# Third-tile expert loads moved from the GpSimd queue to the sync queue, with the projection-weight split done in pieces and the second half of the residual sums added later

A Trainium2 kernel in raw Bass, reviewed for correctness before it was run.

## The reference

~~~python
import numpy as np
import jax
import jax.numpy as jnp
def _softmax(x, axis=-1):
    return jax.nn.softmax(x, axis=axis)
def _gelu(x):
    return jax.nn.gelu(x, approximate=True)
def _silu(x):
    return jax.nn.silu(x)
def _sigmoid(x):
    return jax.nn.sigmoid(x)
def _layernorm(x, axis=-1, eps=1e-05):
    m = jnp.mean(x, axis=axis, keepdims=True)
    v = jnp.var(x, axis=axis, keepdims=True)
    return (x - m) / jnp.sqrt(v + eps)
def _scatter_add(tgt, idx, src, axis=0):
    return tgt.at[idx].add(src)
def _segment_sum(src, seg, n):
    return jax.ops.segment_sum(src, seg, n)
kernel_name = 'mk_hybrid_d1_jaxref_r8_a47c65'
def setup_inputs(seed: int=0):
    np.random.seed(seed)
    _w = jnp.asarray
    def _L0_attn_a_setup():
        import jax, jax.numpy as jnp
        import numpy as np
        B, S, H = (4, 256, 256)
        key = jax.random.key(seed)
        k1, k2, k3 = jax.random.split(key, 3)
        xav_qkv = float(np.sqrt(6.0 / (H + 3 * H)))
        xav_out = float(np.sqrt(6.0 / (H + H)))
        return {'hidden_states': jax.random.normal(k1, (B, S, H), dtype=jnp.float32), 'w_qkv': jax.random.uniform(k2, (3 * H, H), minval=-xav_qkv, maxval=xav_qkv, dtype=jnp.float32), 'b_qkv': jnp.zeros((3 * H,), dtype=jnp.float32), 'w_out': jax.random.uniform(k3, (H, H), minval=-xav_out, maxval=xav_out, dtype=jnp.float32), 'b_out': jnp.zeros((H,), dtype=jnp.float32)}
    _L0_attn_a_in = _L0_attn_a_setup()
    def _L0_attn_b_setup():
        import jax, jax.numpy as jnp
        import numpy as np
        ROPE_BASE = 10000.0
        ROPE_SCALE = 1.0
        ATTN_SCALE = 0.08838834764831845
        WINDOW = 128
        EPS = 1e-06
        def rms_norm(x, scale):
            var = jnp.mean(jnp.square(x), axis=-1, keepdims=True)
            return x * jax.lax.rsqrt(var + EPS) * scale
        def apply_rope(x, positions):
            H = x.shape[-1]
            frac = jnp.arange(0, H, 2, dtype=jnp.float32) / H
            timescale = ROPE_BASE ** frac
            sinusoid = positions[..., None].astype(jnp.float32) / timescale
            sinusoid = sinusoid / ROPE_SCALE
            sin = jnp.sin(sinusoid)[:, :, None, :]
            cos = jnp.cos(sinusoid)[:, :, None, :]
            x1, x2 = jnp.split(x, 2, axis=-1)
            return jnp.concatenate([x1 * cos - x2 * sin, x2 * cos + x1 * sin], axis=-1).astype(x.dtype)
        key = jax.random.key(seed)
        ks = jax.random.split(key, 4)
        B, T, D, N, K, H = (1, 512, 256, 16, 8, 128)
        return {'x': jax.random.normal(ks[0], (B, T, D), jnp.float32), 'q_kernel': jax.random.normal(ks[1], (N, D, H), jnp.float32) * D ** (-0.5), 'kv_kernel': jax.random.normal(ks[2], (2, K, D, H), jnp.float32) * D ** (-0.5), 'out_kernel': jax.random.normal(ks[3], (N, H, D), jnp.float32) * (N * H) ** (-0.5), 'q_norm_scale': jnp.ones((H,), jnp.float32), 'k_norm_scale': jnp.ones((H,), jnp.float32)}
    _L0_attn_b_in = _L0_attn_b_setup()
    def _L0_ffn_setup():
        import jax, jax.numpy as jnp
        import numpy as np
        TOP_K = 6
        CAP_FACTOR = 2
        def _moe_block(x2d, wg_router, w_gate, w_up, w_down, ws_gate, ws_up, ws_down):
            T, D = x2d.shape
            E = wg_router.shape[0]
            scores = jax.nn.softmax(x2d @ wg_router.T, axis=-1)
            topk_w, topk_idx = jax.lax.top_k(scores, TOP_K)
            topk_w = topk_w / (jnp.sum(topk_w, axis=-1, keepdims=True) + 1e-20)
            flat_idx = topk_idx.reshape(-1)
            oh = jax.nn.one_hot(flat_idx, E, dtype=jnp.int32)
            pos = jnp.cumsum(oh, axis=0) - 1
            pos_in_e = jnp.take_along_axis(pos, flat_idx[:, None], axis=1)[:, 0]
            C = CAP_FACTOR * (T * TOP_K // E)
            valid = pos_in_e < C
            safe_pos = jnp.where(valid, pos_in_e, 0)
            tok_id = jnp.repeat(jnp.arange(T), TOP_K)
            vmask = valid[:, None].astype(x2d.dtype)
            x_rep = x2d[tok_id] * vmask
            xe = jnp.zeros((E, C, D), x2d.dtype).at[flat_idx, safe_pos].add(x_rep)
            g = jnp.einsum('ecd,edf->ecf', xe, w_gate)
            u = jnp.einsum('ecd,edf->ecf', xe, w_up)
            ye = jnp.einsum('ecf,efd->ecd', jax.nn.silu(g) * u, w_down)
            y_tok = ye[flat_idx, safe_pos] * vmask
            y = jnp.sum(y_tok.reshape(T, TOP_K, D) * topk_w[..., None], axis=1)
            sh = jax.nn.silu(x2d @ ws_gate) * (x2d @ ws_up) @ ws_down
            return y + sh
        key = jax.random.key(seed)
        ks = jax.random.split(key, 9)
        B, S, D, F, E = (1, 256, 256, 176, 32)
        FS = F * 2
        s = 0.02
        return {'hidden_states': jax.random.normal(ks[0], (B, S, D), jnp.float32), 'wg_router': jax.random.normal(ks[1], (E, D), jnp.float32) * s, 'w_gate': jax.random.normal(ks[2], (E, D, F), jnp.float32) * s, 'w_up': jax.random.normal(ks[3], (E, D, F), jnp.float32) * s, 'w_down': jax.random.normal(ks[4], (E, F, D), jnp.float32) * s, 'ws_gate': jax.random.normal(ks[5], (D, FS), jnp.float32) * s, 'ws_up': jax.random.normal(ks[6], (D, FS), jnp.float32) * s, 'ws_down': jax.random.normal(ks[7], (FS, D), jnp.float32) * s}
    _L0_ffn_in = _L0_ffn_setup()
    _d = {'L0_attn_a_hidden_states': _L0_attn_a_in['hidden_states'], 'L0_attn_a_w_qkv': _L0_attn_a_in['w_qkv'], 'L0_attn_a_b_qkv': _L0_attn_a_in['b_qkv'], 'L0_attn_a_w_out': _L0_attn_a_in['w_out'], 'L0_attn_a_b_out': _L0_attn_a_in['b_out'], 'L0_attn_b_q_kernel': _L0_attn_b_in['q_kernel'], 'L0_attn_b_kv_kernel': _L0_attn_b_in['kv_kernel'], 'L0_attn_b_out_kernel': _L0_attn_b_in['out_kernel'], 'L0_attn_b_q_norm_scale': _L0_attn_b_in['q_norm_scale'], 'L0_attn_b_k_norm_scale': _L0_attn_b_in['k_norm_scale'], 'L0_ffn_wg_router': _L0_ffn_in['wg_router'], 'L0_ffn_w_gate': _L0_ffn_in['w_gate'], 'L0_ffn_w_up': _L0_ffn_in['w_up'], 'L0_ffn_w_down': _L0_ffn_in['w_down'], 'L0_ffn_ws_gate': _L0_ffn_in['ws_gate'], 'L0_ffn_ws_up': _L0_ffn_in['ws_up'], 'L0_ffn_ws_down': _L0_ffn_in['ws_down']}
    _x0 = _d['L0_attn_a_hidden_states']
    _d['L0_attn_a_hidden_states'] = jax.random.normal(jax.random.fold_in(jax.random.key(seed), 1), (2, 512, 256), dtype=_x0.dtype)
    del _x0
    return _d
def reference(L0_attn_a_hidden_states, L0_attn_a_w_qkv, L0_attn_a_b_qkv, L0_attn_a_w_out, L0_attn_a_b_out, L0_attn_b_q_kernel, L0_attn_b_kv_kernel, L0_attn_b_out_kernel, L0_attn_b_q_norm_scale, L0_attn_b_k_norm_scale, L0_ffn_wg_router, L0_ffn_w_gate, L0_ffn_w_up, L0_ffn_w_down, L0_ffn_ws_gate, L0_ffn_ws_up, L0_ffn_ws_down):
    def _L0_attn_a_ref(hidden_states, w_qkv, b_qkv, w_out, b_out):
        import jax, jax.numpy as jnp
        import numpy as np
        B, S, H = (4, 256, 256)
        Bc, Sc, Hc = hidden_states.shape
        scaling = jnp.sqrt(jnp.asarray(Hc, hidden_states.dtype))
        qkv = jnp.einsum('bsh,oh->bso', hidden_states, w_qkv) + b_qkv
        q, k, v = jnp.split(qkv, 3, axis=-1)
        scores = jnp.einsum('bqh,bkh->bqk', q, k) / scaling
        probs = jax.nn.softmax(scores, axis=-1)
        context = jnp.einsum('bqk,bkh->bqh', probs, v)
        out = jnp.einsum('bsh,oh->bso', context, w_out) + b_out
        return out
    def _L0_attn_b_ref(x, q_kernel, kv_kernel, out_kernel, q_norm_scale, k_norm_scale):
        import jax, jax.numpy as jnp
        import numpy as np
        ROPE_BASE = 10000.0
        ROPE_SCALE = 1.0
        ATTN_SCALE = 0.08838834764831845
        WINDOW = 128
        EPS = 1e-06
        def rms_norm(x, scale):
            var = jnp.mean(jnp.square(x), axis=-1, keepdims=True)
            return x * jax.lax.rsqrt(var + EPS) * scale
        def apply_rope(x, positions):
            H = x.shape[-1]
            frac = jnp.arange(0, H, 2, dtype=jnp.float32) / H
            timescale = ROPE_BASE ** frac
            sinusoid = positions[..., None].astype(jnp.float32) / timescale
            sinusoid = sinusoid / ROPE_SCALE
            sin = jnp.sin(sinusoid)[:, :, None, :]
            cos = jnp.cos(sinusoid)[:, :, None, :]
            x1, x2 = jnp.split(x, 2, axis=-1)
            return jnp.concatenate([x1 * cos - x2 * sin, x2 * cos + x1 * sin], axis=-1).astype(x.dtype)
        B, T, D = x.shape
        N, _, H = q_kernel.shape
        K = kv_kernel.shape[1]
        G = N // K
        q = jnp.einsum('btd,ndh->btnh', x, q_kernel)
        kv = jnp.einsum('bsd,ckdh->cbskh', x, kv_kernel)
        k, v = (kv[0], kv[1])
        q = rms_norm(q, q_norm_scale)
        k = rms_norm(k, k_norm_scale)
        positions = jnp.broadcast_to(jnp.arange(T)[None, :], (B, T))
        q = apply_rope(q, positions)
        k = apply_rope(k, positions)
        i = jnp.arange(T)[:, None]
        j = jnp.arange(T)[None, :]
        mask = (j <= i) & (i - j < WINDOW)
        qg = q.reshape(B, T, K, G, H)
        logits = jnp.einsum('btkgh,bskh->bkgts', qg * ATTN_SCALE, k)
        logits = jnp.where(mask[None, None, None], logits, jnp.finfo(logits.dtype).min)
        probs = jax.nn.softmax(logits, axis=-1)
        enc = jnp.einsum('bkgts,bskh->btkgh', probs, v).reshape(B, T, N, H)
        return jnp.einsum('btnh,nhd->btd', enc, out_kernel)
    def _L0_ffn_ref(hidden_states, wg_router, w_gate, w_up, w_down, ws_gate, ws_up, ws_down):
        import jax, jax.numpy as jnp
        import numpy as np
        TOP_K = 6
        CAP_FACTOR = 2
        def _moe_block(x2d, wg_router, w_gate, w_up, w_down, ws_gate, ws_up, ws_down):
            T, D = x2d.shape
            E = wg_router.shape[0]
            scores = jax.nn.softmax(x2d @ wg_router.T, axis=-1)
            topk_w, topk_idx = jax.lax.top_k(scores, TOP_K)
            topk_w = topk_w / (jnp.sum(topk_w, axis=-1, keepdims=True) + 1e-20)
            flat_idx = topk_idx.reshape(-1)
            oh = jax.nn.one_hot(flat_idx, E, dtype=jnp.int32)
            pos = jnp.cumsum(oh, axis=0) - 1
            pos_in_e = jnp.take_along_axis(pos, flat_idx[:, None], axis=1)[:, 0]
            C = CAP_FACTOR * (T * TOP_K // E)
            valid = pos_in_e < C
            safe_pos = jnp.where(valid, pos_in_e, 0)
            tok_id = jnp.repeat(jnp.arange(T), TOP_K)
            vmask = valid[:, None].astype(x2d.dtype)
            x_rep = x2d[tok_id] * vmask
            xe = jnp.zeros((E, C, D), x2d.dtype).at[flat_idx, safe_pos].add(x_rep)
            g = jnp.einsum('ecd,edf->ecf', xe, w_gate)
            u = jnp.einsum('ecd,edf->ecf', xe, w_up)
            ye = jnp.einsum('ecf,efd->ecd', jax.nn.silu(g) * u, w_down)
            y_tok = ye[flat_idx, safe_pos] * vmask
            y = jnp.sum(y_tok.reshape(T, TOP_K, D) * topk_w[..., None], axis=1)
            sh = jax.nn.silu(x2d @ ws_gate) * (x2d @ ws_up) @ ws_down
            return y + sh
        B, S, D = hidden_states.shape
        x2d = hidden_states.reshape(-1, D)
        out = _moe_block(x2d, wg_router, w_gate, w_up, w_down, ws_gate, ws_up, ws_down)
        return out.reshape(B, S, D)
    x = L0_attn_a_hidden_states
    x = x + _L0_attn_a_ref(_layernorm(x, axis=-1), L0_attn_a_w_qkv, L0_attn_a_b_qkv, L0_attn_a_w_out, L0_attn_a_b_out)
    x = x + _L0_ffn_ref(_layernorm(x, axis=-1), L0_ffn_wg_router, L0_ffn_w_gate, L0_ffn_w_up, L0_ffn_w_down, L0_ffn_ws_gate, L0_ffn_ws_up, L0_ffn_ws_down)
    x = x + _L0_attn_b_ref(_layernorm(x, axis=-1), L0_attn_b_q_kernel, L0_attn_b_kv_kernel, L0_attn_b_out_kernel, L0_attn_b_q_norm_scale, L0_attn_b_k_norm_scale)
    x = x + _L0_ffn_ref(_layernorm(x, axis=-1), L0_ffn_wg_router, L0_ffn_w_gate, L0_ffn_w_up, L0_ffn_w_down, L0_ffn_ws_gate, L0_ffn_ws_up, L0_ffn_ws_down)
    return x
_drawn_inputs = setup_inputs
def setup_inputs(seed=0):
    import zlib
    import numpy as np
    out = dict(_drawn_inputs(seed))
    spreads = {'L0_attn_a_b_qkv': (0.0, 0.1),
     'L0_attn_a_b_out': (0.0, 0.1),
     'L0_attn_b_q_norm_scale': (1.0, 0.57),
     'L0_attn_b_k_norm_scale': (1.0, 0.6)}
    factors = {'L0_ffn_wg_router': 5.714,
     'L0_ffn_w_gate': 5.085,
     'L0_ffn_w_up': 5.002,
     'L0_ffn_w_down': 5.002}
    for name, (base, spread) in spreads.items():
        noise = np.random.default_rng([zlib.crc32(name.encode()), seed]).standard_normal(out[name].shape)
        drawn = base * np.exp(spread * noise) if base else spread * noise
        out[name] = jnp.asarray(drawn.astype(out[name].dtype))
    for name, factor in factors.items():
        out[name] = (out[name] * factor).astype(out[name].dtype)
    return out
~~~

## The kernel before

This version passed the check below.

Parts that the change does not touch are left out, as marked.

~~~python
from contextlib import ExitStack
import concourse.bass as bass
import numpy as np
from concourse import mybir
ALU = mybir.AluOpType
ACT = mybir.ActivationFunctionType
F32 = mybir.dt.float32
F32R = mybir.dt.float32r
BF16 = mybir.dt.bfloat16
I32 = mybir.dt.int32
U16 = mybir.dt.uint16
U32 = mybir.dt.uint32
X = mybir.AxisListType.X
P = 128
D = 256
DC = D // P
TOK = 1024
TILES = TOK // P
BATCHES = 2
BT = TILES // BATCHES
SEQ = BT * P
E = 32
TOP_K = 6
F_EXP = 176
F_SH = 352
CAP = 2 * (TOK * TOP_K // E)
SLOTS = E * CAP
ST = 2
MAIN = ST * P
assert CAP == MAIN + P
MOST_FULL = min(E, (TOK * TOP_K) // (MAIN + 1))
ROW = 320
ID = D + E
SPARE = ST * P
ZERO = 3072
CLEARED = 16 * (SLOTS * ROW // P // ZERO + 2 * 3)
ROUNDS = (MOST_FULL + 7) // 8
F_HALF = F_EXP // 2
GU = 2 * F_EXP
EW = DC * GU + 2 * D
SHT = (F_SH + P - 1) // P
SW = 3 * D
LOGITS, PICKS, GATES, PLACES = range(1, 5)
FULL = 1 + BATCHES * PLACES
NOWHERE = 1.0e6
SCORE_BANKS = (0, 1, 4, 5)
NQ = 16
NKV = 8
HD = 128
WINDOW = 128
assert WINDOW == P
QKV_B = (NQ + 2 * NKV) * HD
WB = QKV_B - 4 * HD
CH = 4
K_CHUNKS = NKV // CH
Q_CHUNKS = NQ // CH
CHUNKS = 2 * K_CHUNKS + Q_CHUNKS
T_ORDER = [2, 3, 0, 1, 4, 5]
PLACE = [0, 1, 2, 3, 2, 3]
T_STEP = [3, 4, 4, 5, 6, 7]
SCALE_B = 0.08838834764831845
EPS_LN = 1e-5
EPS_RMS = 1e-6
MASKED = -1e30
OVER = 21504
STEPS_RSQRT = 12
STEPS_LN = 2 * BT + STEPS_RSQRT
STEPS_B = BATCHES * STEPS_LN + TILES * (2 * STEPS_RSQRT + 1) + 3 * NKV * TILES
RSQRT_MAGIC = float(0x5F3759DF)
# ... lines 70 to 77 left out
def program(nc, x_in, w_qkv_a, b_qkv_a, w_out_a, b_out_a, w_qkv_b, w_out_b, q_scale, k_scale, w_router,
            w_shared, w_gate_up, w_down, identity_in, before_in, rope_in, mask_in, slot_rows, expert_out, out):
    with ExitStack() as ctx:
        token_rows = nc.dram_tensor("token_rows", (SLOTS, ROW), F32, kind="Internal").ap()
        sums_0 = [t[0:TOK + SPARE, :] for t in (slot_rows, expert_out)]
        sums_1 = [nc.dram_tensor(f"sums_{k}", (TOK + SPARE, D), F32, kind="Internal").ap()
                  for k in ("even", "odd")]
        def sb(name, shape, dt=F32):
            return ctx.enter_context(nc.sbuf_tensor(name, shape, dt))
        def sem(name):
            return ctx.enter_context(nc.semaphore(name))
# ... lines 89 to 177 left out
        bank = [ctx.enter_context(nc.psum_tensor(f"bank{k}", [P, 512], F32)) for k in range(8)]
# ... lines 179 to 197 left out
        EACH = dict(g_mm=2 * SHT, u_mm=2 * SHT, silu=2 * SHT, hid=2 * SHT, hhi=2 * SHT, hlo=2 * SHT, d_mm=2 * SHT,
# ... lines 199 to 248 left out
        def xn_tile(i):
            return (i + BT) % TILES
        def transpose_rows(into, place, c, done):
            for i in range(BT):
                last = nc.tensor.transpose(into[:, i * P:(i + 1) * P], xn[:, place + i, c * P:(c + 1) * P],
                                           identity[:, :])
            last.then_inc(done, 1)
        def matmul3(out, hi, lo, rhs_hi, rhs_lo, start, stop):
            nc.tensor.matmul(out, hi, rhs_lo, start=start, stop=False)
# ... lines 258 to 275 left out
        assert at <= DC * WB
        def shared_loads(sp, s, first=0, end=SHT):
            for j in range(first, end):
                if j >= 2:
                    sp.wait_ge(s["whi"], j - 1)
                    sp.wait_ge(s["wlo"], j - 1)
                sp.dma_start(raw[:, j % 2, 0:SW], w_shared[j]).then_inc((s["raw0"], s["raw1"])[j % 2], 16)
        rows_of = token_rows.rearrange("(e r) d -> e r d", r=CAP)
        def expert_traffic(sp, layer, sums):
            s = f[layer]
            ins = (s["in0"], s["in1"])
            row_view = rows_of[:, 0:MAIN, :].rearrange("e (p m) d -> e p (m d)", m=ST)
            def gate_up(e, par, early=False):
                if early:
                    sp.wait_ge(s["wlo"], e + 2)
                else:
                    sp.wait_ge(s["ewlo"], e - 1)
                sp.dma_start(raw[:, 1 - par, 0:DC * GU],
                             w_gate_up[bass.ds(e, 1)].rearrange("o p n -> p (o n)")) \
                    .then_inc((s["raw1"], s["raw0"])[par], 16)
            def down(e, par, early=False):
                if not early:
                    sp.wait_ge(s["edlo"], e - 1)
                sp.dma_start(raw[0:F_HALF, 1 - par, DC * GU:EW],
                             w_down[bass.ds(e, 1)].rearrange("o p n -> p (o n)")) \
                    .then_inc((s["dn0"], s["dn1"])[par], 16)
            def rows(e, par, early=False):
                if not early:
                    sp.wait_ge(s["t_mm"], e - 1)
                    sp.wait_ge(s["taken"], e - 1)
                sp.dma_start(rows_in[:, par].rearrange("p m d -> p (m d)"),
                             row_view[bass.ds(e, 1)].rearrange("o p n -> p (o n)")).then_inc(ins[par], 16)
            for e in range(2):
                gate_up(e, e, early=True)
                down(e, e, early=True)
            sp.wait_ge(sent, 16 * TILES * TOP_K * (layer + 1))
            for e in range(2):
                rows(e, e, early=True)
            sp.wait_ge(s["x"], TILES // 2)
            sp.dma_start(sums[0][0:TOK, :].rearrange("(i p) d -> p i d", p=P), x_tok[:, :, :]) \
                .then_inc(x_stored, 16)
            for e in range(2):
                rows(e + 2, e)
                gate_up(e + 2, e)
                down(e + 2, e)
            with sp.Fori(1, E // 2 - 1) as k:
                for par in range(2):
                    e = 2 * k + par
                    rows(e + 2, par)
                    gate_up(e + 2, par)
                    down(e + 2, par)
        def sums_back(sp, layer, sums):
            sp.wait_ge(all_added, layer + 1)
            for b in range(BATCHES):
                tiles = slice(BT * b, BT * (b + 1))
                for t, of in ((x_tok, sums[0]), (odd_sums, sums[1])):
                    sp.dma_start(t[:, tiles, :], of[b * SEQ:(b + 1) * SEQ, :].rearrange("(i p) d -> p i d", p=P)) \
                        .then_inc(sums_loaded[b], 16)
        @block.sync
        def _(sp):
            xv = x_in.rearrange("(b i p) d -> b p i d", b=BATCHES, p=P)
            sp.dma_start(x_tok[:, 0:BT, :], xv[0]).then_inc(x_loaded, 16)
            sp.dma_start(identity[:, :], identity_in).then_inc(x_loaded, 16)
            sp.dma_start(w_raw_a[:, :, :], w_qkv_a.rearrange("(c p) n -> p c n", p=P)).then_inc(wa_loaded, 16)
# ... lines 340 to 362 left out
            shared_loads(sp, f[0], 0, 1)
            sp.wait_ge(a["x"], 2 * BATCHES)
            sp.dma_start(w_raw_b, w_qkv_b.rearrange("p c n -> p (c n)")).then_inc(wb_loaded, 16)
            sp.dma_start(rope_raw, rope_in).then_inc(rope_loaded, 16)
# ... lines 367 to 374 left out
            sums_back(sp, 0, sums_0)
            sp.wait_ge(x_summed, BATCHES)
            shared_loads(sp, f[1], 1, 2)
            sp.wait_ge(f[1]["route_mm"], 1)
# ... lines 379 to 382 left out
            for b in range(BATCHES):
                sp.wait_ge(x_summed, BATCHES + b + 1)
                sp.dma_start(out[b * SEQ:(b + 1) * SEQ, :].rearrange("(i p) d -> p i d", p=P),
                             x_tok[:, BT * b:BT * (b + 1), :]).then_inc(x_stored, 16)
            sp.wait_ge(x_stored, 16 * (2 + BATCHES))
        def router_logits(pe, s, g, into):
            pe.wait_ge(const_loaded, 64)
# ... lines 390 to 395 left out
        def count_earlier(pe, s, g, into, total=None):
            pe.wait_ge(s["routed"], PICKS + PLACES * g)
            for i in range(BT * g, BT * g + BT):
                for k in range(i + 1):
# ... lines 400 to 477 left out
        def ffn_pe(pe, s):
# ... lines 479 to 548 left out
            def gate_up(k, par, m, early):
# ... lines 550 to 563 left out
                last.then_inc(s["gu_mm"], 1)
            def turn_hidden(u, v, early=False):
                pe.wait_ge(s["h"], u + 1)
                if not (early and v < 2):
# ... lines 568 to 571 left out
                last.then_inc(s["ht_mm"], 1)
            def down_rows(e, par, m, u, v, early=False):
                if m == 0:
                    pe.wait_ge(s["dhi"], e + 1)
                    pe.wait_ge(s["edlo"], e + 1)
                pe.wait_ge(s["htlo"], u + 1)
                if not (early and v < 2):
# ... lines 579 to 584 left out
                last.then_inc(s["dn_mm"], 1)
            def pair(k, early=False, end=False):
                for v in range(2 * ST):
                    par, m = v // ST, v % ST
# ... lines 589 to 603 left out
            def turn_more(j):
                pe.wait_ge(s["more"], 48 * j + 48)
                pe.wait_ge(s["tlo"], DC * j + DC * E)
                for c in range(DC):
                    last = nc.tensor.transpose(bank[c][:, 0:P], rows_in[:, 0, 0, c * P:(c + 1) * P],
                                               identity[:, :])
                last.then_inc(s["t_mm"], 1)
            u = ST * E
            turn_hidden(u - 1, 2 * ST - 1)
# ... lines 613 to 616 left out
            with pe.Fori(0, count) as j:
                pe.wait_ge(s["whi"], j + (E + SHT + 1))
                pe.wait_ge(s["ewlo"], j + (E + 1))
                pe.wait_ge(s["tlo"], DC * j + DC * (E + 1))
                pe.wait_ge(s["h"], j + ST * E)
# ... lines 622 to 632 left out
                pe.wait_ge(s["dhi"], j + (E + 1))
                pe.wait_ge(s["edlo"], j + (E + 1))
                pe.wait_ge(s["htlo"], j + (ST * E + 1))
                pe.wait_ge(s["copied"], j + ST * E)
                for k in range(2):
                    h, w = slice(k * P, (k + 1) * P), slice(DC * GU + k * D, DC * GU + (k + 1) * D)
                    last = matmul3(bank[6][:, 0:D], he_hi[0:F_HALF, 0, h], he_lo[0:F_HALF, 0, h],
                                   we_hi[0:F_HALF, 0, w], we_lo[0:F_HALF, 0, w], k == 0, k == 1)
                last.then_inc(s["dn_mm"], 1)
                turn_more(j + 1)
        def attention_b_pe(pe):
            KQ = K_CHUNKS + Q_CHUNKS
            pe.wait_ge(bb["whi"], 2 * DC)
            pe.wait_ge(bb["wlo"], 2 * DC)
            pe.wait_ge(wb_loaded, 32)
            def batch_transposes(b):
                pe.wait_ge(bb["xn"], BT * b + BT)
                if b:
                    pe.wait_ge(bb["v"], K_CHUNKS * BT * b)
                for c in range(DC):
                    transpose_rows(bank[c], BT, c, bb["xnT"])
            def project(t, c):
                n = CHUNKS * t + c
                if t % BT == 0 and c == 0:
                    pe.wait_ge(bb["xhi"], DC * (t // BT) + DC)
                    pe.wait_ge(bb["xlo"], DC * (t // BT) + DC)
# ... lines 659 to 670 left out
            def transposed(t, m):
# ... lines 672 to 678 left out
                for k in range(CH):
                    last = nc.tensor.transpose(bank[2][:, k * P:(k + 1) * P],
                                               roped[PLACE[c]][:, k // 2, k % 2, :], identity[:, :])
                last.then_inc(bb["t_mm"], 1)
            def keys_of(t):
                return range(2) if t % BT else (1,)
# ... lines 685 to 816 left out
        def ffn_act(act, s):
# ... lines 818 to 863 left out
            def split_rows(k, par, early=False):
                e = 2 * k + par
                act.wait_ge(s["t_mm"], e + 1)
                if not early:
                    act.wait_ge(s["gu_mm"], ST * e - ST)
                for c in range(DC):
                    nc.scalar.activation(xe_hi[:, par, c * MAIN:(c + 1) * MAIN], bank[c][:, 0:MAIN], ACT.Copy) \
                        .then_inc(s["thi"], 1)
            def silu(u, v, early=False):
                act.wait_ge(s["gu_mm"], u + 1)
                if not (early and v < 2):
                    act.wait_ge(s["h"], u - 1)
                nc.scalar.activation(gate_sb[:, v % 2, :], bank[2 + v % 2][:, 0:F_EXP], ACT.Silu) \
                    .then_inc(s["gate"], 1)
            def split_hidden(u, v, early=False):
                act.wait_ge(s["ht_mm"], u + 1)
                if not (early and v < 2):
                    act.wait_ge(s["dn_mm"], u - 1)
                nc.scalar.activation(he_hi[0:F_HALF, v % 2, :], bank[4 + v % 2][0:F_HALF, 0:2 * P], ACT.Copy) \
                    .then_inc(s["hthi"], 1)
            def copy_result(k, u, v, early=False):
                par, m = v // ST, v % ST
                e = 2 * k + par
                act.wait_ge(s["dn_mm"], u + 1)
                if m == 0:
                    act.wait_ge(s["taken"], e + 1)
                if m == 0 and not early:
                    act.wait_ge((s["out0"], s["out1"])[par], 16 * ST * k)
                gate = gates[:, bass.ds(e, 1), m]
                nc.scalar.activation(rows_out[:, par, m, :], bank[6 + v % 2][:, 0:D], ACT.Copy, scale=gate) \
                    .then_inc(s["copied"], 1)
            def pair(k, early=False, end=False, behind=0):
                for v in range(2 * ST):
                    par, m = v // ST, v % ST
# ... lines 898 to 917 left out
            def more_gate_up(j):
                act.wait_ge(s["more"], 48 * j + 48)
                act.wait_ge(s["gu_mm"], j + ST * (E - 1))
                nc.scalar.activation(we_hi[:, 0, 0:DC * GU], raw[:, 1, 0:DC * GU], ACT.Copy) \
                    .then_inc(s["whi"], 1)
            def more_rows(j):
                act.wait_ge(s["t_mm"], j + (E + 1))
                for c in range(DC):
                    nc.scalar.activation(xe_hi[:, 0, c * MAIN:c * MAIN + P], bank[c][:, 0:P], ACT.Copy) \
# ... lines 927 to 933 left out
            more_gate_up(0)
            copy_result(E // 2 - 1, u - 2, 2 * ST - 2)
            more_rows(0)
            more_down(0)
            copy_result(E // 2 - 1, u - 1, 2 * ST - 1)
            count = act.value_load(full_count[0:1, 0:1], min_val=1, max_val=MOST_FULL)
            with act.Fori(0, count) as j:
                act.wait_ge(s["gu_mm"], j + (ST * E + 1))
                nc.scalar.activation(gate_sb[:, 0, :], bank[2][:, 0:F_EXP], ACT.Silu).then_inc(s["gate"], 1)
                act.wait_ge(s["ht_mm"], j + (ST * E + 1))
                nc.scalar.activation(he_hi[0:F_HALF, 0, :], bank[4][0:F_HALF, 0:2 * P], ACT.Copy) \
                    .then_inc(s["hthi"], 1)
                act.wait_ge(s["more"], 48 * j + 96)
                nc.scalar.activation(we_hi[:, 0, 0:DC * GU], raw[:, 1, 0:DC * GU], ACT.Copy) \
                    .then_inc(s["whi"], 1)
                act.wait_ge(s["dn_mm"], j + (ST * E + 1))
                act.wait_ge(s["taken"], j + (E + 1))
                act.wait_ge(s["out0"], 16 * j + 16 * ST * (E // 2))
                nc.scalar.activation(rows_out[:, 0, 0, :], bank[6][:, 0:D], ACT.Copy, scale=gates[:, E, 0:1]) \
                    .then_inc(s["copied"], 1)
                more_rows(j + 1)
                nc.scalar.activation(we_hi[0:F_HALF, 0, DC * GU:EW], raw[0:F_HALF, 1, DC * GU:EW], ACT.Copy) \
                    .then_inc(s["dhi"], 1)
            act.wait_ge(s["ewlo"], count + (E + 1))
            act.wait_ge(s["edlo"], count + (E + 1))
            nc.scalar.activation(gate_sb[:, 0, 0:1], expert_ids[:, 0:1], ACT.Copy)
        def attention_b_act(act):
            act.wait_ge(wb_loaded, 32)
            w_raw = split(w_raw_b, DC)
            for c in range(DC):
                nc.scalar.activation(halves[:, 0, c * WB:(c + 1) * WB], w_raw[:, c, 0:WB], ACT.Copy) \
                    .then_inc(bb["whi"], 1)
                nc.scalar.activation(wb(0, c, CHUNKS - 1), w_raw[:, c, WB:QKV_B], ACT.Copy).then_inc(bb["whi"], 1)
            KQ = K_CHUNKS + Q_CHUNKS
            def round_rows(b):
                for c in range(DC):
                    act.wait_ge(bb["xnT"], DC * b + c + 1)
                    nc.scalar.activation(xT_hi[:, c, 0:SEQ], bank[c][:, :], ACT.Copy).then_inc(bb["xhi"], 1)
            def square(t, c):
                act.wait_ge(bb["proj"], CHUNKS * t + c + 1)
                src = bank[c % 2][:, :]
                if c < KQ:
                    n = KQ * t + c
                    if n >= 2:
                        act.wait_ge(bb["sum"], n - 1)
                    nc.scalar.activation(squares[:, c % 2, :], src, ACT.Square).then_inc(bb["sq"], 1)
                else:
                    k = (c - KQ) * CH * HD
                    nc.scalar.activation(v_b[:, t % 3, k:k + CH * HD], src, ACT.Copy).then_inc(bb["v"], 1)
            def copy_transposed(t, m):
                c = T_ORDER[m]
                act.wait_ge(bb["t_mm"], KQ * t + m + 1)
                if c < K_CHUNKS:
                    dst = kT[:, t % 3, c * CH:(c + 1) * CH, :]
                else:
                    dst = qT[:, t % 2, (c - K_CHUNKS) * CH:(c - K_CHUNKS + 1) * CH, :]
                nc.scalar.activation(dst, split(bank[2][:, :], CH), ACT.Copy).then_inc(bb["t"], 1)
            def exponentials(t, g):
                n = NKV * t + g
# ... lines 993 to 1002 left out
            def copy_probs(t, g):
# ... lines 1004 to 1008 left out
                nc.scalar.activation(pT_b[:, n % 2, k, :], split(bank[3][:, :], 2)[:, k, :],
                                     ACT.Copy).then_inc(bb["pt"], 1)
            def copy_encoded(t, g):
                act.wait_ge(bb["e_mm"], NKV * t + g + 1)
                if t:
                    act.wait_ge(bb["o_mm"], NKV * (t - 1) + g + 1)
                nc.scalar.activation(encT[:, 2 * g:2 * g + 2, :], split(bank[7][:, 0:D], 2),
                                     ACT.Copy).then_inc(bb["e"], 1)
            round_rows(0)
            for c in range(CHUNKS):
# ... lines 1019 to 1119 left out
        UNTIL_LOGITS, UNTIL_GATES = 2, 2 + 3 + 2 * BT + 12
# ... lines 1121 to 1172 left out
        def ffn_dve(dve, layer, steps, x_ready, x_count, between=None):
# ... lines 1174 to 1254 left out
            def split_rows(k, par, early=False):
# ... lines 1256 to 1258 left out
                for c in range(DC):
                    x = slice(c * MAIN, (c + 1) * MAIN)
                    dve.wait_ge(s["thi"], DC * e + c + 1)
                    nc.vector.tensor_tensor(xe_lo[:, par, x], bank[c][:, 0:MAIN], xe_hi[:, par, x].bitcast(F32),
                                            ALU.subtract).then_inc(s["tlo"], 1)
            def take(k, par):
                e = 2 * k + par
# ... lines 1266 to 1268 left out
                nc.vector.tensor_tensor(row_ids[:, bass.ds(e, 1), :].rearrange("p o m -> p m o"),
                                        rows_in[:, par, :, ID:ID + 1],
                                        unfilled[:, bass.ds(e, 1), 0:ST].rearrange("p o m -> p m o"),
                                        ALU.max).then_inc(s["taken"], 1)
            def hidden(u, v, early=False):
                dve.wait_ge(s["gate"], u + 1)
                if not (early and v < 2):
                    dve.wait_ge(s["ht_mm"], u - 1)
                nc.vector.tensor_tensor(h_sb[:, v % 2, :], gate_sb[:, v % 2, :], bank[2 + v % 2][:, F_EXP:GU],
                                        ALU.mult).then_inc(s["h"], 1)
            def split_hidden(u, v, early=False):
                dve.wait_ge(s["hthi"], u + 1)
                if not (early and v < 2):
                    dve.wait_ge(s["dn_mm"], u - 1)
                nc.vector.tensor_tensor(he_lo[0:F_HALF, v % 2, :], bank[4 + v % 2][0:F_HALF, 0:2 * P],
                                        he_hi[0:F_HALF, v % 2, :].bitcast(F32), ALU.subtract) \
                    .then_inc(s["htlo"], 1)
            def split_gate_up(k, par, early=False):
                e = 2 * k + par
                dve.wait_ge(s["whi"], e + SHT + 1)
                if not early:
                    dve.wait_ge(s["gu_mm"], ST * e - ST)
                w = slice(0, DC * GU)
                nc.vector.tensor_tensor(we_lo[:, par, w], raw[:, 1 - par, w], we_hi[:, par, w].bitcast(F32),
                                        ALU.subtract).then_inc(s["ewlo"], 1)
            def split_down(k, par, early=False):
                e = 2 * k + par
                dve.wait_ge(s["dhi"], e + 1)
# ... lines 1297 to 1299 left out
                nc.vector.tensor_tensor(we_lo[0:F_HALF, par, w], raw[0:F_HALF, 1 - par, w],
                                        we_hi[0:F_HALF, par, w].bitcast(F32), ALU.subtract) \
                    .then_inc(s["edlo"], 1)
            def pair(k, early=False, end=False):
                for v in range(2 * ST):
                    par, m = v // ST, v % ST
# ... lines 1306 to 1323 left out
            def more_gate_up(j):
                w = slice(0, DC * GU)
                dve.wait_ge(s["whi"], j + (E + SHT + 1))
                nc.vector.tensor_tensor(we_lo[:, 0, w], raw[:, 1, w], we_hi[:, 0, w].bitcast(F32),
                                        ALU.subtract).then_inc(s["ewlo"], 1)
            def more_rows(j):
                for c in range(DC):
                    x = slice(c * MAIN, c * MAIN + P)
                    dve.wait_ge(s["thi"], DC * j + (DC * E + c + 1))
                    nc.vector.tensor_tensor(xe_lo[:, 0, x], bank[c][:, 0:P], xe_hi[:, 0, x].bitcast(F32),
                                            ALU.subtract).then_inc(s["tlo"], 1)
            def more_down(j):
                w = slice(DC * GU, EW)
                dve.wait_ge(s["dhi"], j + (E + 1))
                nc.vector.tensor_tensor(we_lo[0:F_HALF, 0, w], raw[0:F_HALF, 1, w],
                                        we_hi[0:F_HALF, 0, w].bitcast(F32), ALU.subtract).then_inc(s["edlo"], 1)
            def take_more(j, first=False):
                dve.wait_ge(s["more"], 48 * j + 48)
                if not first:
                    dve.wait_ge(s["ids"], 3 * j)
                e = dve.value_load(full_ids[0:1, bass.ds(j, 1)], min_val=0, max_val=E - 1)
                nc.vector.tensor_copy(gates[:, E, 0:1], rows_in[:, 0, 0, bass.ds(D + e, 1)])
                nc.vector.tensor_tensor(third_id[:, :], rows_in[:, 0, 0, ID:ID + 1],
                                        unfilled[:, bass.ds(e, 1), ST], ALU.max).then_inc(s["taken"], 1)
            split_hidden(ST * E - 1, 2 * ST - 1)
            dve.wait_ge(s["ewlo"], E)
            more_gate_up(0)
            more_rows(0)
            more_down(0)
            take_more(0, first=True)
            count = dve.value_load(full_count[0:1, 0:1], min_val=1, max_val=MOST_FULL)
            with dve.Fori(0, count) as j:
                dve.wait_ge(s["gate"], j + (ST * E + 1))
                nc.vector.tensor_tensor(h_sb[:, 0, :], gate_sb[:, 0, :], bank[2][:, F_EXP:GU], ALU.mult) \
                    .then_inc(s["h"], 1)
                dve.wait_ge(s["hthi"], j + (ST * E + 1))
                nc.vector.tensor_tensor(he_lo[0:F_HALF, 0, :], bank[4][0:F_HALF, 0:2 * P],
                                        he_hi[0:F_HALF, 0, :].bitcast(F32), ALU.subtract) \
                    .then_inc(s["htlo"], 1)
                more_gate_up(j + 1)
                more_rows(j + 1)
                more_down(j + 1)
                take_more(j + 1)
            for c in range(DC if between else 0):
                between(c)
            for b in range(BATCHES):
                add_sums(dve, layer, b)
        def split_weights_b(c):
            w_raw = split(w_raw_b, DC)
            nc.vector.wait_ge(bb["whi"], 2 * c + 2)
            part_hi = halves[:, 0, c * WB:(c + 1) * WB]
            nc.vector.tensor_tensor(halves[:, 1, c * WB:(c + 1) * WB], w_raw[:, c, 0:WB],
                                    part_hi.bitcast(F32), ALU.subtract).then_inc(bb["wlo"], 1)
            nc.vector.tensor_tensor(wb(1, c, CHUNKS - 1), w_raw[:, c, WB:QKV_B],
                                    wb(0, c, CHUNKS - 1).bitcast(F32), ALU.subtract).then_inc(bb["wlo"], 1)
        def attention_b_dve(dve, route_steps):
            KQ = K_CHUNKS + Q_CHUNKS
            dve.wait_ge(x_summed, BATCHES)
            steps = Steps(dve, bb["step"])
            normalise(steps, 0, bb["xn"])
            dve.wait_ge(bb["tab"], 4)
            def rest_of_rows(b):
                for c in range(DC):
                    dve.wait_ge(bb["xhi"], DC * b + c + 1)
                    nc.vector.tensor_tensor(xT_lo[:, c, 0:SEQ], bank[c][:, :], xT_hi[:, c, 0:SEQ].bitcast(F32),
                                            ALU.subtract).then_inc(bb["xlo"], 1)
            def residual(t):
                dve.wait_ge(bb["o_mm"], NKV * (t + 1))
                xt = x_tok[:, t, :]
                nc.vector.tensor_tensor(xt, xt, bank[4][:, 0:D], ALU.add).then_inc(bb["x"], 1)
            def rotate(t, c, newton):
                n = KQ * t + c
                tab = 2 if c < K_CHUNKS else 0
# ... lines 1397 to 1444 left out
            class Norms:
# ... lines 1446 to 1450 left out
                def step(self):
# ... lines 1452 to 1455 left out
                    if self.k == 0:
                        dve.wait_ge(bb["sum"], KQ * self.t + (K_CHUNKS if self.keys else KQ))
                    if self.k < STEPS_RSQRT:
                        rsqrt_step(self.k, steps, ss[:, self.t % 2, heads], EPS_RMS, 1.0 / HD, n, rstd)
# ... lines 1460 to 1474 left out
            for c in range(KQ):
                rotate(0, c, norms.step)
                sums(0, c)
                norms.start(c)
                norms.finish()
            maximum(0, 0, norms.step)
            maximum(0, 1, norms.step)
            other = None
            for t in range(TILES):
                more = t + 1 < TILES
                norms = Norms(t + 1)
                if t == 1:
                    other = normalising(steps, BT, bb["xn"])
                if t == BT + 1:
                    dve.wait_ge(bb["x"], BT)
                    other = normalising(route_steps, 0, f[1]["xn"])
                if t == TILES - 2:
                    other = routing(dve, 1, route_steps, 0, bank[2][:, 0:BT * E], bank[2][:, 0:BT * E])
                for g in range(NKV):
                    if g == 0 and more and (t + 1) % BT == 0:
                        rest_of_rows((t + 1) // BT)
                    probabilities(t, g, norms.step)
                    if g + 2 < NKV:
                        maximum(t, g + 2, norms.step)
                    if g == K_CHUNKS + 1:
# ... lines 1500 to 1537 left out
        def ffn_pool(pool, layer, sums, between=None):
            s = f[layer]
            for i in range(TILES):
                if i % BT == 0:
                    pool.wait_ge(s["routed"], PLACES * (i // BT + 1))
                for k in range(TOP_K):
                    nc.gpsimd.indirect_dma_start(
# ... lines 1545 to 1549 left out
            def add_rows(e):
                k, par = e // 2, e % 2
                outs = (s["out0"], s["out1"])[par]
                pool.wait_ge(s["copied"], ST * e + ST)
                if k:
                    pool.wait_ge(outs, 16 * ST * k)
                for m in range(ST):
                    nc.gpsimd.indirect_dma_start(
                        out=sums[par], out_offset=bass.IndirectOffsetOnAxis(ap=row_ids[:, e, m:m + 1], axis=0),
                        in_=rows_out[:, par, m, :], in_offset=None, bounds_check=TOK + SPARE - 1,
                        compute_op=ALU.add).then_inc(outs, 16)
            pool.wait_ge(x_stored, 16 * (layer + 1))
            for e in range(2, E):
                add_rows(e - 2)
            def load_more(j, first=False):
                e = pool.value_load(full_ids[0:1, bass.ds(j, 1)], min_val=0, max_val=E - 1)
                for done in (s["ewlo"], s["edlo"], s["t_mm"], s["taken"]):
                    pool.wait_ge(done, E - 1 if first else j + E)
                if not first:
                    pool.wait_ge(s["ids"], 3 * j - 2)
                nc.gpsimd.tensor_tensor(pool_turn[:, :], expert_ids[:, 0:1], expert_ids[:, 0:1], ALU.add) \
                    .then_inc(s["ids"], 1)
                pool.dma_start(raw[:, 1, 0:DC * GU],
                               w_gate_up[bass.ds(e, 1)].rearrange("o p n -> p (o n)")).then_inc(s["more"], 16)
                pool.dma_start(raw[0:F_HALF, 1, DC * GU:EW],
                               w_down[bass.ds(e, 1)].rearrange("o p n -> p (o n)")).then_inc(s["more"], 16)
                pool.dma_start(rows_in[:, 0, 0, :], rows_of[bass.ds(e, 1), MAIN:CAP, :]
                               .rearrange("o p d -> p (o d)")).then_inc(s["more"], 16)
            pool.wait_ge(s["routed"], FULL)
            load_more(0, first=True)
            for e in range(E - 2, E):
                add_rows(e)
            count = pool.value_load(full_count[0:1, 0:1], min_val=1, max_val=MOST_FULL)
            with pool.Fori(0, count) as j:
                load_more(j + 1)
                pool.wait_ge(s["copied"], j + (ST * E + 1))
                pool.wait_ge(s["out0"], 16 * j + 16 * ST * (E // 2))
                nc.gpsimd.tensor_tensor(row_ids[:, E, 0:1], third_id[:, :], expert_ids[:, 0:1].bitcast(U32), ALU.add) \
                    .then_inc(s["ids"], 1)
                pool.wait_ge(s["ids"], 3 * j + 3)
                nc.gpsimd.tensor_tensor(pool_turn[:, :], expert_ids[:, 0:1], expert_ids[:, 0:1], ALU.add) \
                    .then_inc(s["ids"], 1)
                nc.gpsimd.indirect_dma_start(
                    out=sums[0], out_offset=bass.IndirectOffsetOnAxis(ap=row_ids[:, E, 0:1], axis=0),
                    in_=rows_out[:, 0, 0, :], in_offset=None, bounds_check=TOK + SPARE - 1,
                    compute_op=ALU.add).then_inc(s["out0"], 16)
            pool.wait_ge(s["more"], 48 * count + 48)
            pool.wait_ge(s["out0"], 16 * count + 16 * ST * (E // 2))
            pool.wait_ge(s["out1"], 16 * ST * (E // 2))
            pool.wait_ge(s["ids"], 3 * count + 1)
            nc.gpsimd.tensor_tensor(pool_turn[:, :], expert_ids[:, 0:1], expert_ids[:, 0:1],
                                    ALU.add).then_inc(all_added, 1)
        @block.gpsimd
        def _(pool):
            nc.gpsimd.iota(expert_ids[:, :], pattern=[[1, E]], base=0, channel_multiplier=0,
                           allow_small_or_imprecise_dtypes=True).then_inc(made, 1)
            nc.gpsimd.memset(zeros, 0.0).then_inc(made, 1)
            nc.gpsimd.memset(raw[:, :, SW:EW], 0.0).then_inc(made, 1)
            for t, pattern, base, by in (
                    (slot_of[:, 0:ST], [[1, ST]], 0, ST), (slot_of[:, ST:ST + 1], [[1, 1]], MAIN, 1),
                    (spare[:, 0:ST], [[P, ST]], TOK, 1), (spare[:, ST:ST + 1], [[1, 1]], TOK, 1),
                    (xn[:, BT:TILES, ID], [[P, BT]], 0, 1), (xn[:, 0:BT, ID], [[P, BT]], SEQ, 1)):
                nc.gpsimd.iota(t, pattern=pattern, base=base, channel_multiplier=by,
                               allow_small_or_imprecise_dtypes=True)
            nc.gpsimd.memset(xn[:, :, ID + 1:ROW], 0.0).then_inc(made, 1)
            pool.wait_ge(wo_a_loaded, 32)
            with pool.Fori(0, BATCHES) as b:
# ... lines 1617 to 1622 left out
            KQ = K_CHUNKS + Q_CHUNKS
            for t in range(TILES):
                for c in range(KQ):
                    n = KQ * t + c
                    pool.wait_ge(bb["rotated"], n + 1)
                    if c >= 4:
                        pool.wait_ge(bb["t_mm"], KQ * t + T_ORDER.index(c - 2) + 1)
                    elif t:
                        last = c if c < K_CHUNKS else c + 2
                        pool.wait_ge(bb["t_mm"], KQ * (t - 1) + T_ORDER.index(last) + 1)
                    nc.gpsimd.tensor_tensor(roped[PLACE[c]], by_twos(rope_a[:, c % 2]), by_twos(rope_b[:, c % 2]),
                                            ALU.add).then_inc(bb["rot"], 1)
                    if c == K_CHUNKS:
                        pool.wait_ge(bb["rk"], t + 1)
# ... lines 1637 to 1655 left out
def kernel(L0_attn_a_hidden_states, L0_attn_a_w_qkv, L0_attn_a_b_qkv, L0_attn_a_w_out, L0_attn_a_b_out,
# ... lines 1657 to 1698 left out
    args = [nc.dram_tensor(n, v.shape, mybir.dt.from_np(v.dtype), kind="ExternalInput").ap()
            for n, v in arrays.items()]
    out = nc.dram_tensor("out_x", (TOK, D), F32, kind="ExternalOutput").ap()
    slot_rows, expert_out = (nc.dram_tensor(n, (SLOTS, D), F32, kind="Internal").ap()
# ... lines 1703 to 1707 left out
~~~

## The change

The third tiles of over-full experts are now fetched by the sync engine, each transfer issued as soon as its own buffer is free, so that GpSimd only scatters results. In the same loop ScalarE copies a finished result out before it rounds the next tile's weights. The high/low split of attention B's projection weights runs in 1024-column pieces, so VectorE can follow ScalarE closely. VectorE also normalises the first batch before adding the second batch's sums, which hides that load.

~~~diff
--- before.py
+++ after.py
@@ -50,8 +50,10 @@
 WINDOW = 128
 assert WINDOW == P
 QKV_B = (NQ + 2 * NKV) * HD
 WB = QKV_B - 4 * HD
+PIECE = 1024
+PIECES = -(-WB // PIECE) + 1
 CH = 4
 K_CHUNKS = NKV // CH
 Q_CHUNKS = NQ // CH
 CHUNKS = 2 * K_CHUNKS + Q_CHUNKS
@@ -323,8 +325,25 @@
                     e = 2 * k + par
                     rows(e + 2, par)
                     gate_up(e + 2, par)
                     down(e + 2, par)
+            def third_tile(j, first=False):
+                sp.wait_ge(s["ewlo"], E - 1 if first else j + E)
+                e = sp.value_load(full_ids[0:1, bass.ds(j, 1)], min_val=0, max_val=E - 1)
+                sp.dma_start(raw[:, 1, 0:DC * GU],
+                             w_gate_up[bass.ds(e, 1)].rearrange("o p n -> p (o n)")).then_inc(s["more"], 16)
+                sp.wait_ge(s["edlo"], E - 1 if first else j + E)
+                sp.dma_start(raw[0:F_HALF, 1, DC * GU:EW],
+                             w_down[bass.ds(e, 1)].rearrange("o p n -> p (o n)")).then_inc(s["more"], 16)
+                sp.wait_ge(s["t_mm"], E - 1 if first else j + E)
+                sp.wait_ge(s["taken"], E - 1 if first else j + E)
+                sp.dma_start(rows_in[:, 0, 0, :], rows_of[bass.ds(e, 1), MAIN:CAP, :]
+                             .rearrange("o p d -> p (o d)")).then_inc(s["more"], 16)
+            sp.wait_ge(s["routed"], FULL)
+            third_tile(0, first=True)
+            count = sp.value_load(full_count[0:1, 0:1], min_val=1, max_val=MOST_FULL)
+            with sp.Fori(0, count) as j:
+                third_tile(j + 1)
         def sums_back(sp, layer, sums):
             sp.wait_ge(all_added, layer + 1)
             for b in range(BATCHES):
                 tiles = slice(BT * b, BT * (b + 1))
@@ -641,10 +660,10 @@
                 last.then_inc(s["dn_mm"], 1)
                 turn_more(j + 1)
         def attention_b_pe(pe):
             KQ = K_CHUNKS + Q_CHUNKS
-            pe.wait_ge(bb["whi"], 2 * DC)
-            pe.wait_ge(bb["wlo"], 2 * DC)
+            pe.wait_ge(bb["whi"], PIECES * DC)
+            pe.wait_ge(bb["wlo"], PIECES * DC)
             pe.wait_ge(wb_loaded, 32)
             def batch_transposes(b):
                 pe.wait_ge(bb["xn"], BT * b + BT)
                 if b:
@@ -942,16 +961,16 @@
                 nc.scalar.activation(gate_sb[:, 0, :], bank[2][:, 0:F_EXP], ACT.Silu).then_inc(s["gate"], 1)
                 act.wait_ge(s["ht_mm"], j + (ST * E + 1))
                 nc.scalar.activation(he_hi[0:F_HALF, 0, :], bank[4][0:F_HALF, 0:2 * P], ACT.Copy) \
                     .then_inc(s["hthi"], 1)
-                act.wait_ge(s["more"], 48 * j + 96)
-                nc.scalar.activation(we_hi[:, 0, 0:DC * GU], raw[:, 1, 0:DC * GU], ACT.Copy) \
-                    .then_inc(s["whi"], 1)
                 act.wait_ge(s["dn_mm"], j + (ST * E + 1))
                 act.wait_ge(s["taken"], j + (E + 1))
                 act.wait_ge(s["out0"], 16 * j + 16 * ST * (E // 2))
                 nc.scalar.activation(rows_out[:, 0, 0, :], bank[6][:, 0:D], ACT.Copy, scale=gates[:, E, 0:1]) \
                     .then_inc(s["copied"], 1)
+                act.wait_ge(s["more"], 48 * j + 96)
+                nc.scalar.activation(we_hi[:, 0, 0:DC * GU], raw[:, 1, 0:DC * GU], ACT.Copy) \
+                    .then_inc(s["whi"], 1)
                 more_rows(j + 1)
                 nc.scalar.activation(we_hi[0:F_HALF, 0, DC * GU:EW], raw[0:F_HALF, 1, DC * GU:EW], ACT.Copy) \
                     .then_inc(s["dhi"], 1)
             act.wait_ge(s["ewlo"], count + (E + 1))
@@ -960,10 +979,12 @@
         def attention_b_act(act):
             act.wait_ge(wb_loaded, 32)
             w_raw = split(w_raw_b, DC)
             for c in range(DC):
-                nc.scalar.activation(halves[:, 0, c * WB:(c + 1) * WB], w_raw[:, c, 0:WB], ACT.Copy) \
-                    .then_inc(bb["whi"], 1)
+                for k in range(0, WB, PIECE):
+                    n = min(PIECE, WB - k)
+                    nc.scalar.activation(halves[:, 0, c * WB + k:c * WB + k + n], w_raw[:, c, k:k + n], ACT.Copy) \
+                        .then_inc(bb["whi"], 1)
                 nc.scalar.activation(wb(0, c, CHUNKS - 1), w_raw[:, c, WB:QKV_B], ACT.Copy).then_inc(bb["whi"], 1)
             KQ = K_CHUNKS + Q_CHUNKS
             def round_rows(b):
                 for c in range(DC):
@@ -1339,9 +1360,9 @@
                                         we_hi[0:F_HALF, 0, w].bitcast(F32), ALU.subtract).then_inc(s["edlo"], 1)
             def take_more(j, first=False):
                 dve.wait_ge(s["more"], 48 * j + 48)
                 if not first:
-                    dve.wait_ge(s["ids"], 3 * j)
+                    dve.wait_ge(s["ids"], 2 * j - 1)
                 e = dve.value_load(full_ids[0:1, bass.ds(j, 1)], min_val=0, max_val=E - 1)
                 nc.vector.tensor_copy(gates[:, E, 0:1], rows_in[:, 0, 0, bass.ds(D + e, 1)])
                 nc.vector.tensor_tensor(third_id[:, :], rows_in[:, 0, 0, ID:ID + 1],
                                         unfilled[:, bass.ds(e, 1), ST], ALU.max).then_inc(s["taken"], 1)
@@ -1365,23 +1386,28 @@
                 more_down(j + 1)
                 take_more(j + 1)
             for c in range(DC if between else 0):
                 between(c)
-            for b in range(BATCHES):
-                add_sums(dve, layer, b)
+            add_sums(dve, layer, 0)
+            if not between:
+                add_sums(dve, layer, 1)
         def split_weights_b(c):
             w_raw = split(w_raw_b, DC)
-            nc.vector.wait_ge(bb["whi"], 2 * c + 2)
-            part_hi = halves[:, 0, c * WB:(c + 1) * WB]
-            nc.vector.tensor_tensor(halves[:, 1, c * WB:(c + 1) * WB], w_raw[:, c, 0:WB],
-                                    part_hi.bitcast(F32), ALU.subtract).then_inc(bb["wlo"], 1)
+            for k in range(0, WB, PIECE):
+                n = min(PIECE, WB - k)
+                of = slice(c * WB + k, c * WB + k + n)
+                nc.vector.wait_ge(bb["whi"], PIECES * c + k // PIECE + 1)
+                nc.vector.tensor_tensor(halves[:, 1, of], w_raw[:, c, k:k + n], halves[:, 0, of].bitcast(F32),
+                                        ALU.subtract).then_inc(bb["wlo"], 1)
+            nc.vector.wait_ge(bb["whi"], PIECES * (c + 1))
             nc.vector.tensor_tensor(wb(1, c, CHUNKS - 1), w_raw[:, c, WB:QKV_B],
                                     wb(0, c, CHUNKS - 1).bitcast(F32), ALU.subtract).then_inc(bb["wlo"], 1)
         def attention_b_dve(dve, route_steps):
             KQ = K_CHUNKS + Q_CHUNKS
-            dve.wait_ge(x_summed, BATCHES)
+            dve.wait_ge(x_summed, 1)
             steps = Steps(dve, bb["step"])
             normalise(steps, 0, bb["xn"])
+            add_sums(dve, 0, 1)
             dve.wait_ge(bb["tab"], 4)
             def rest_of_rows(b):
                 for c in range(DC):
                     dve.wait_ge(bb["xhi"], DC * b + c + 1)
@@ -1483,8 +1509,9 @@
             for t in range(TILES):
                 more = t + 1 < TILES
                 norms = Norms(t + 1)
                 if t == 1:
+                    dve.wait_ge(x_summed, BATCHES)
                     other = normalising(steps, BT, bb["xn"])
                 if t == BT + 1:
                     dve.wait_ge(bb["x"], BT)
                     other = normalising(route_steps, 0, f[1]["xn"])
@@ -1560,44 +1587,27 @@
                         compute_op=ALU.add).then_inc(outs, 16)
             pool.wait_ge(x_stored, 16 * (layer + 1))
             for e in range(2, E):
                 add_rows(e - 2)
-            def load_more(j, first=False):
-                e = pool.value_load(full_ids[0:1, bass.ds(j, 1)], min_val=0, max_val=E - 1)
-                for done in (s["ewlo"], s["edlo"], s["t_mm"], s["taken"]):
-                    pool.wait_ge(done, E - 1 if first else j + E)
-                if not first:
-                    pool.wait_ge(s["ids"], 3 * j - 2)
-                nc.gpsimd.tensor_tensor(pool_turn[:, :], expert_ids[:, 0:1], expert_ids[:, 0:1], ALU.add) \
-                    .then_inc(s["ids"], 1)
-                pool.dma_start(raw[:, 1, 0:DC * GU],
-                               w_gate_up[bass.ds(e, 1)].rearrange("o p n -> p (o n)")).then_inc(s["more"], 16)
-                pool.dma_start(raw[0:F_HALF, 1, DC * GU:EW],
-                               w_down[bass.ds(e, 1)].rearrange("o p n -> p (o n)")).then_inc(s["more"], 16)
-                pool.dma_start(rows_in[:, 0, 0, :], rows_of[bass.ds(e, 1), MAIN:CAP, :]
-                               .rearrange("o p d -> p (o d)")).then_inc(s["more"], 16)
             pool.wait_ge(s["routed"], FULL)
-            load_more(0, first=True)
             for e in range(E - 2, E):
                 add_rows(e)
             count = pool.value_load(full_count[0:1, 0:1], min_val=1, max_val=MOST_FULL)
             with pool.Fori(0, count) as j:
-                load_more(j + 1)
                 pool.wait_ge(s["copied"], j + (ST * E + 1))
                 pool.wait_ge(s["out0"], 16 * j + 16 * ST * (E // 2))
                 nc.gpsimd.tensor_tensor(row_ids[:, E, 0:1], third_id[:, :], expert_ids[:, 0:1].bitcast(U32), ALU.add) \
                     .then_inc(s["ids"], 1)
-                pool.wait_ge(s["ids"], 3 * j + 3)
+                pool.wait_ge(s["ids"], 2 * j + 1)
                 nc.gpsimd.tensor_tensor(pool_turn[:, :], expert_ids[:, 0:1], expert_ids[:, 0:1], ALU.add) \
                     .then_inc(s["ids"], 1)
                 nc.gpsimd.indirect_dma_start(
                     out=sums[0], out_offset=bass.IndirectOffsetOnAxis(ap=row_ids[:, E, 0:1], axis=0),
                     in_=rows_out[:, 0, 0, :], in_offset=None, bounds_check=TOK + SPARE - 1,
                     compute_op=ALU.add).then_inc(s["out0"], 16)
-            pool.wait_ge(s["more"], 48 * count + 48)
             pool.wait_ge(s["out0"], 16 * count + 16 * ST * (E // 2))
             pool.wait_ge(s["out1"], 16 * ST * (E // 2))
-            pool.wait_ge(s["ids"], 3 * count + 1)
+            pool.wait_ge(s["ids"], 2 * count)
             nc.gpsimd.tensor_tensor(pool_turn[:, :], expert_ids[:, 0:1], expert_ids[:, 0:1],
                                     ALU.add).then_inc(all_added, 1)
         @block.gpsimd
         def _(pool):
~~~

## The check

The check is the build for the chip, then a run in the instruction-level simulator with its race detector on. The run must end, and the outputs must be finite and agree with the reference within bounds. The ways it can end:

A. it passes
B. a data race: two accesses to the same memory (SBUF, PSUM or DRAM) that nothing orders, a PSUM bank conflict among them
C. a semaphore race: a wait that different increments can meet, or an increment or clear that is not ordered with a wait and can change what the wait sees
D. deadlock or hang: instructions wait on each other for ever, whether the build finds the cycle, the simulator stops, or the run times out
E. NaN or inf turns up in an output or on the way
F. wrong values: finite, but they differ from the reference by more than the check allows
G. a read of memory that was never written or still holds another tile's data, or an access out of bounds
H. the build refuses the kernel: no space, an operand or instruction that the hardware rules do not allow, or a check of the builder such as low-precision accumulation
I. the chip stops the program with an error

## The review, before the run

**Third-tile buffers (`raw[:, 1]`, `rows_in[:, 0, 0]`).** SP now writes them. Tile 0 waits for `E - 1` on each semaphore. Expert E-2 is the last main user of these slots, so E-1 increments is exact.
- In the loop `third_tile(j + 1)` waits for `j + 1 + E`. `ewlo` covers VectorE's read and, through `whi`, ScalarE's read.
- `edlo` covers the down part in the same way. `t_mm` and `taken` cover PE and VectorE on the rows.
- `token_rows` is complete, because SP passed the `sent` wait earlier.

**`more`.** Each tile adds 48, and every wait is a multiple of 48. The DMA page of the Trainium skill warns that in-flight transfers sharing a semaphore can fill each other's counts.
- The first transfer of tile j+1 needs `ewlo` at j+1+E. That follows `whi`, which follows ScalarE's wait for 48(j+1).
- All three earlier transfers have therefore landed. PE's or VectorE's wait for 48(j+1) may still be pending, but only those three can have met it.

**Dropped Pool wait on `more`.** The last, unused tile is awaited by ScalarE (`48 * j + 96` at j = count-1) and by `take_more(count)`. `shared_loads(sp, f[1], 1, 2)` overwrites `raw[:, 1]` only after `x_summed` reaches 2, which comes later on VectorE. Layer 1's scatter into `token_rows` waits for `routed`, also after it. SP's reads of `full_ids` precede those transfers, so layer 1's rewrite is ordered.

**`ids`.** There are two increments per trip. Row ids bring it to 2j+1 and `pool_turn` to 2j+2.
- `take_more(j + 1)` waits for 2(j+1)-1 = 2j+1, so Pool has read `third_id`. Pool had itself waited for `copied`, so ScalarE has read `gates[:, E, 0:1]`.
- Pool's own wait is 2j+1 and the final one is 2·count; both match. Consecutive increments on Pool without a wait between them existed before.

**ScalarE order and deadlock.** The result copy needs `dn_mm`. That needs `htlo` of this trip and `dhi`, `edlo` and `copied` of earlier work. The next load needs only tile j's progress. No cycle appears, for trip 0 or the last. The largest index is 23, as before.

**Overwriting `we_hi`.** The gate/up matmul finished before the silu at the top of the trip. The down matmul finished before the copy. Both writes are safe.

**Weight pieces.** WB is 3584, so four pieces (the last of 512) plus the separate chunk give `PIECES` = 5. VectorE waits for 5c+1 to 5c+4, then 5c+5. PE waits for 10 on both semaphores. Slices match on both engines.

**Sums.** Layer 0 passes `between`, so batch 1 is added in `attention_b_dve`. Layer 1 adds both batches in place. SP issues both batches' loads without waiting between them, so `add_sums(dve, 0, 1)` cannot block for ever. `dve.wait_ge(x_summed, BATCHES)` at t == 1 precedes the batch 1 normalisation. `x_tok` halves are disjoint.

**Least trusted place.** `bb["xn"]` for batch 0 no longer implies that `odd_sums` of batch 1 has been consumed. Before `add_sums(dve, 0, 1)` finishes, VectorE may write `xn`, PE may write banks 0 and 1, and ScalarE may write `xT_hi`. Projection waits for `bb["xlo"]`, which VectorE produces afterwards, so nothing further can run early. If the omitted allocation overlays `odd_sums` on `xn` or `xT_hi`, this is a race. An omitted wait for `2 * DC` on `bb["wlo"]` would also now pass too early. No shown line suggests either.

**Build and numerics.** SP already uses loop-indexed DMA sources, and the other engines use the same `value_load` and register-count `Fori` forms. The arithmetic is unchanged.

Chances: A 67%, B 14%, C 6%, D 5%, E 1%, F 2%, G 2%, H 2%, I 1%.

Forecast: A

## The result

The version passed the check. It also gave the right result on a Trainium2 chip.

## Which parts matter

Each of these was run through the same check:

- the change without its part at lines 1369 to 1384 (from `for b in range(BATCHES):`) of the kernel before: failed with a data race ("RaceCondition: Single-core race (core 0) / READ(halves) without proper synchronization with prior op WRITE(halves) which is Activation instruction #395, but this READ is only synchronized with Activation instructions through #394. / Prior Instruction I-4419 : ACT Activation out=[dt.float32r@halves_set+2048:[[14336, 128], [1, 1024]]] in=[dt.float32@over_set+2048:[[21504, 128], [1, 1024]], 0, 1, 0] func=ActivationFunctionType.Copy  update:S[b_whi]++1")
- the change without its part at lines 1487 to 1579 (from `other = normalising(steps, BT, bb["xn"])`) of the kernel before: failed with a data race ("RaceCondition: Single-core race (core 0) / WRITE(raw) without proper synchronization with prior op WRITE(raw) that updates f0_more to 16, but this WRITE only waited on f0_more >= 0. Both are SDMA packets (numbered per (queue, engine) ring, over the whole run, in the order their producers registered them): prior is packets on HWDGE queue of SP (qSPDynamicHW) engines 0,1,2,3,4,5,6,7,8,9,10,11,12,13,14,15 (#135 on engine 0); current is packets on SWDGE queue 0 (qPoolDynamic) engines 0,1,2,3,4,5,6,7,8,9,10,11,12,13,14,15 (#108 on engine 0): different DMA que")

## Why

**Weight pieces.** `WB` is 3584 and `PIECE` is 1024, so ScalarE rounds each half in pieces of 1024, 1024, 1024 and 512 columns, then the separate last chunk. That gives `PIECES` = 5 increments of `bb["whi"]` per half.

VectorE waits with `nc.vector.wait_ge(bb["whi"], PIECES * c + k // PIECE + 1)` before each matching slice, and with `PIECES * (c + 1)` before the last chunk. PE waits for `PIECES * DC` = 10.

The first run with a part left out decides this place. The old reader waited for `2 * c + 2`, which is 2 at c = 0, and then read all 3584 columns. Two increments now cover only columns 0 to 2047. The reported unordered write starts at `halves_set+2048` and is 1024 long, which is the third piece of half 0. The detector says the read was ordered only through the instruction before it. The same part restored the old `add_sums` loop, but the report does not concern it.

**One issuer for the third tiles.** SP's first transfer of tile 0 into `raw[:, 1]` waits for `ewlo` at `E - 1` = 31, which is expert 30, the last main user of that slot. In the loop `third_tile(j + 1)` waits for `j + 1 + E`, which follows VectorE's and ScalarE's reads of tile j.

The second run decides that Pool's loading of tile 0 must go. Counted from the hunk header, the part ends at `load_more(0, first=True)`, so Pool still loaded tile 0. It wrote `raw` unordered with SP's transfer that "updates f0_more to 16".

**The count on `more`.** Each tile adds 48. SP's first transfer of tile j+1 needs `ewlo` at j+1+E. That follows ScalarE's rounding of tile j's gate/up weights, which waited for 48(j+1). So all three earlier transfers have landed before the next tile adds anything. The DMA page of the Trainium skill warns that transfers in flight on one semaphore can fill each other's counts; waiting only for whole tiles, with no tile started before the one before it has landed, avoids that here.

Pool's removed wait for `48 * count + 48` is replaced by ScalarE's `48 * j + 96` at j = count-1 and by `take_more(count)`, which are the same number.

**The count on `ids`.** Two increments per trip remain: `row_ids` reaches 2j+1 and `pool_turn` 2j+2. `take_more(j + 1)` waits for 2j+1, so `third_id` has been read. Pool waited for `copied` before that increment, so ScalarE has read `gates[:, E, 0:1]`.

Had `3 * j` stayed, VectorE at the end of trip 0 would wait for 3, while Pool's next increment, if another trip follows, needs ScalarE's next `copied`. That copy waits for the very `taken` VectorE has not yet given. It would hang (not run).

**Later sums.** Batch 1 of layer 0 is added by `add_sums(dve, 0, 1)` after batch 0 is normalised. SP issues both batches' loads without a wait between them, so batch 1's load does not wait for VectorE's work on batch 0. Layer 1 has no `between` and adds both batches in place. Adding batch 1 of layer 0 in both places would add its odd sums a second time (not run; the body of `add_sums` is left out).

**Not settled.** The second part also took out `dve.wait_ge(x_summed, BATCHES)` at t == 1, but the run stopped on `raw`, so it does not show whether that wait is needed. No run isolates the `ids` numbers or the reordering in ScalarE's loop. By the code, neither order of that loop waits on itself. How often the loop ran is not shown.

## On a chip

The simulator follows one set of inputs, and the third-tile loop's trip count depends on them; on the chip a transfer's engines also finish independently, as the DMA page of the Trainium skill states, which the waits for multiples of 48 respect. The result printed above shows this version right on a Trainium2 chip. Trip counts that the run did not use remain open, which rests on the code.

## The review in hindsight

The forecast was right. Two steps carried it.

One was the piece count: "VectorE waits for 5c+1 to 5c+4, then 5c+5. PE waits for 10 on both semaphores. Slices match on both engines." The first left-out run failed where VectorE's numbers were put back to the old ones.

The other was the account of who writes `raw[:, 1]` and `rows_in[:, 0, 0]`, with SP as the only loader of the third tiles. The second run broke when Pool loaded tile 0 as well. The review also found what replaces Pool's dropped wait on `more`, and redid the `ids` arithmetic for two increments per trip.

The place named as least trusted, a possible overlay of `odd_sums` on `xn` or `xT_hi`, depended on allocations that are left out. The pass showed no such race. The review marked it as unsupported by any shown line, which was fair.

One real thinness is the deadlock paragraph. "No cycle appears, for trip 0 or the last" is given without naming the waiter and the holder for each wait. Writing out that the next tile's loads need `taken` at j+E+1, given by `take_more(j)` before trip j's result copy, and doing the same for `ewlo`, `edlo` and `t_mm`, would have made it checkable.

## What to carry to other kernels

When one producing step is cut into pieces, recompute every wait on its semaphore and check that each consumer's slice lies within what its count covers; a stale count of 2 let a reader run past the second piece here. When a load moves to another queue, remove the old issuer entirely, because two queues writing one buffer are unordered unless a wait orders them. When increments per trip change, redo the formula at every waiter, and find which remaining wait replaces each one dropped.
